# A change to a kernel

A Trainium2 kernel in Tile. Each change is traced through the code before it is run; then its result is given, and at the end why.

## The inputs

From the reference program:

~~~python
kernel_name = 'mk_sandwich_d1_jaxref_r8_fc04b2'
~~~

The reference program's inputs, by name, type and shape:

~~~text
L0_attn_hidden_states: float32 [4, 512, 256]
L0_attn_in_proj_w: float32 [1024, 256]
L0_attn_conv_w: float32 [512, 4]
L0_attn_conv_b: float32 [512]
L0_attn_x_proj_w: float32 [48, 512]
L0_attn_dt_proj_w: float32 [512, 16]
L0_attn_dt_proj_b: float32 [512]
L0_attn_A: float32 [512, 16]
L0_attn_D: float32 [512]
L0_attn_out_proj_w: float32 [256, 512]
L0_ffn_w_router: float32 [256, 16]
L0_ffn_we1: float32 [16, 256, 128]
L0_ffn_we3: float32 [16, 256, 128]
L0_ffn_we2: float32 [16, 128, 256]
L0_ffn_ws1: float32 [256, 512]
L0_ffn_ws3: float32 [256, 512]
L0_ffn_ws2: float32 [512, 256]
~~~

## The kernel

This version passes the check below. Parts that the changes do not touch are left out, as marked.

~~~python
from contextlib import ExitStack
import concourse.bass as bass
import concourse.tile as tile
from concourse import mybir
from concourse.bass import ts
from concourse.masks import make_identity
from concourse._compat import with_exitstack
F32 = mybir.dt.float32
AF = mybir.ActivationFunctionType
ALU = mybir.AluOpType
AX = mybir.AxisListType
P = 128
B, L, D = 4, 512, 256
DI = 512
NS = 16
R = 16
KC = 4
E, H, HS = 16, 128, 512
TOPK = 4
EPS = 1e-5
CD = D // P
CI = DI // P
U = 256
NU = U // P
UB = L // U
N = B * UB
SS = 4
CS = P // SS
SG = NS // SS
CG = P // CS
NJ = 2
CP = CG // NJ
CSL = SG * CP
SLOTS = CI * CSL
YS = 2 * CP
FR = 42
START = 16
CH = HS // H
EX = CH + E
EB = 2
NB = EX // EB
MS = R + 1 + 2 * NS
RINGS = dict(
    x=3, xr=2, xn=1, xn_t=3, xp=3, sig=2, xt=4, gate=2, ssm=2, dt=1, u=2, mv=6, rstd=6,
    tail=4, bt=2, ct=2, xg=2, rep=3, delta=3, h=3, dbx=3, hc=11, yg=2, o=1, xn2=1, xn_t2=2, lg=2,
    cw=2, cw_t=1, w13=3, w2=4, cwb=4, th=2, g=3, q=2, res=1, f=1, y=1, h1=1, h3=1, po=1,
)
SHIFTS = dict(
)
PATIENCE = dict(
)
GROUPS = dict(
    fA=(1, "x stats rstd norm transpose evict"),
    fB=(1, "pad0 in tail conv sigmoid silu xg0"),
    fC=(1, "x_proj ssm store_bc dt softplus inputs rep"),
    fD=(1, "gin gsig gate xg1"),
    exps=(SLOTS, "exps"),
# ... lines 58 to 76 left out
GROUP_OF = {kind: (g, per) for g, (per, kinds) in GROUPS.items() for kind in kinds.split()}
def shift_of(name):
    kind = name[0] + str(name[2]) if name[0] == "xg" else name[0]
    g, per = GROUP_OF[kind]
    n = name[1] // per
    return SHIFTS[g][n] if g in SHIFTS else 0.0, PATIENCE[g][n] if g in PATIENCE else 0.1
class Plan:
    ACROSS = {
# ... lines 85 to 90 left out
    OTHER = dict(PE=0.15, DVE=0.15, ACT=0.15, POOL=0.15, SP=0.1)
    LAND, RATE = 2.5, 250.0
    TILED, SWITCH = ("sum", "conv", "x_proj", "dt"), 0.1
    BUSY = dict(POOL=5.35, ACT=0.35, SP=6.0)
    def __init__(self, bufs):
        self.bufs, self.tasks, self.names, self.users = bufs, [], {}, {}
    def add(self, name, eng, dur, rank, fn, deps=(), alloc=(), uses=(), kb=0, done=None):
        shift, patience = shift_of(name)
        rank += shift
# ... lines 100 to 109 left out
    def order(self):
        free, landed, was_tiled = dict(self.BUSY), 0.0, False
        filled = {ring: [] for ring in self.bufs}
        waits = {}
        after = {}
# ... lines 115 to 120 left out
        def seen(d, t):
            across = self.ACROSS[d["eng"]]
            return d["done"] if d["done"] is not None else d["end"] + across.get(t["eng"], self.OTHER[d["eng"]])
        def start(t):
            at = free.get(t["eng"], 0.0)
            for d in t["deps"]:
                at = max(at, seen(d, t))
            for ring, _ in t["alloc"]:
                if len(filled[ring]) >= self.bufs[ring]:
                    for d in self.users[filled[ring][-self.bufs[ring]]]:
                        if "end" not in d:
                            return None
                        if d["eng"] != t["eng"]:
                            at = max(at, seen(d, t))
            return at
        while ready:
            first = [t for t in ready if t["done"] is not None]
            if first:
                t = first[0]
                at = 0.0
            else:
                can = [(at, t) for t in ready for at in (start(t),) if at is not None]
                soonest, t = min(can, key=lambda c: (c[0], c[1]["rank"]))
                at, t = min(
# ... lines 145 to 151 left out
            t["end"] = at + t["dur"]
            if t["eng"] == "PE":
                tiled = t["name"][0] in self.TILED
                t["end"] += self.SWITCH * (tiled != was_tiled)
                was_tiled = tiled
            if t["done"] is not None:
                t["end"] = t["done"]
            else:
                free[t["eng"]] = t["end"]
            if t["kb"] and t["done"] is None:
                landed = max(landed, t["end"]) + t["kb"] / self.RATE
                t["end"] = landed + self.LAND
            if t["done"] is None:
                out.append(t)
            for d in after.get(t["at"], ()):
                waits[d["at"]] -= 1
                if not waits[d["at"]]:
                    ready.append(d)
        left = [t["name"] for t in self.tasks if "end" not in t]
        assert not left, left[:20]
        return out
@with_exitstack
def mamba_then_moe(ctx: ExitStack, tc: tile.TileContext, a: dict, out: bass.AP):
    nc = tc.nc
    V, S, G, T = nc.vector, nc.scalar, nc.gpsimd, nc.tensor
    PSUM = bass.MemoryType.PSUM
    ctx.enter_context(tc.manual_schedule())
    const = ctx.enter_context(tc.tile_pool(name="const", bufs=1))
    stat = ctx.enter_context(tc.tile_pool(name="stat", bufs=6))
    work = ctx.enter_context(tc.tile_pool(name="work", bufs=1))
    dram = ctx.enter_context(tc.tile_pool(name="dram", bufs=N, space=bass.MemoryType.DRAM))
    ps_e = ctx.enter_context(tc.tile_pool(name="ps_e", bufs=RINGS["h"], space=PSUM))
    ps = ctx.enter_context(tc.tile_pool(name="ps", bufs=1, space=PSUM))
    x_in = a["x"].rearrange("b (h i p) d -> p (b h) i d", p=P, i=NU)
    out_v = out.rearrange("b (h i p) d -> p (b h) i d", p=P, i=NU)
    xs, xr = {}, {}
    def load_x(n, what=xs, nm="x"):
        what[n] = work.tile([P, NU, D], F32, name=nm, bufs=RINGS[nm])
        nc.sync.dma_start(out=what[n], in_=x_in[:, n])
    xs[0] = work.tile([P, NU, D], F32, name="x", bufs=3)
    nc.sync.dma_start(out=xs[0][:, 0], in_=x_in[:, 0, 0])
    nc.scalar.dma_start(out=xs[0][:, 1], in_=x_in[:, 0, 1])
    w_in = const.tile([P, CD, 2 * DI], F32, name="w_in")
    w_in_v = a["w_in"].rearrange("(k p) e -> p k e", p=P)
    nc.scalar.dma_start(out=w_in[:, :, 0:DI], in_=w_in_v[:, :, 0:DI])
    chan = const.tile([P, CI, KC + 2], F32, name="chan")
    nc.sync.dma_start(out=chan, in_=a["chan"].rearrange("(c p) k -> p c k", p=P))
    load_x(1)
    w_x = const.tile([P, CI, P // 2], F32, name="w_x")
    nc.sync.dma_start(out=w_x, in_=a["w_x"].rearrange("(c p) k -> p c k", p=P))
    one_row = const.tile([P, 1], F32, name="one_row")
    nc.sync.dma_start(out=one_row, in_=a["one_row"])
    w_dt = const.tile([P, DI], F32, name="w_dt")
    for h in range(2):
        nc.sync.dma_start(out=w_dt[h * P // 2 : h * P // 2 + R + 1, :], in_=a["w_dt"])
    a_rep = const.tile([P, CI, SG, CG], F32, name="a_rep")
    nc.sync.dma_start(out=a_rep, in_=a["a_rep"])
    nc.scalar.dma_start(out=w_in[:, :, DI:], in_=w_in_v[:, :, DI:])
    rsel = work.tile([P, CG, P], F32, name="w2", bufs=4)
    nc.sync.dma_start(out=rsel, in_=a["rsel"])
    load_x(2)
    w_out = const.tile([P, CI, D], F32, name="w_out")
    nc.sync.dma_start(out=w_out, in_=a["w_out"].rearrange("(c p) d -> p c d", p=P))
    w_r = const.tile([P, CD, E], F32, name="w_r")
    nc.sync.dma_start(out=w_r, in_=a["w_router"].rearrange("(k p) e -> p k e", p=P))
    ident = const.tile([P, P], F32, name="ident")
    make_identity(nc, ident)
    mhalf = const.tile([P, NU], F32, name="mhalf")
    G.memset(mhalf, -0.5)
    zero = const.tile([P, 1], F32, name="zero")
    G.memset(zero, 0.0)
    spare = const.tile([P, 1], F32, name="spare")
    S.activation(spare, zero, AF.Exp)
    def warm(n, bank):
        t = ps.tile([P, P], F32, name=bank)
        for _ in range(n):
            T.matmul(t, ident, ident, start=True, stop=True)
    warm(20, "f")
    sel = const.tile([P, CS], F32, name="sel")
    V.tensor_reduce(sel, ident.rearrange("p (m s) -> p m s", s=SS), AX.X, ALU.add)
    hb = const.tile([P, CI], F32, name="hb")
    V.tensor_scalar(hb, chan[:, :, KC], 0.5, None, ALU.mult)
    ident2 = const.tile([P, P // 2], F32, name="ident2")
    V.tensor_tensor(ident2, ident[:, : P // 2], ident[:, P // 2 :], ALU.add)
    taps = const.tile([P, CI, KC, P // 2], F32, name="taps")
    def make_taps():
        for c in range(CI):
            for k in range(KC):
                V.tensor_scalar_mul(taps[:, c, k, :], ident2, chan[:, c, k : k + 1])
    carry = const.tile([P, CI, SG, CG], F32, name="carry")
    conv_b = [chan[:, c, KC : KC + 1] for c in range(CI)]
    d_skip = [chan[:, c, KC + 1 : KC + 2] for c in range(CI)]
    def stats_of(t):
        st = stat.tile([P, 2, 3], F32, name="st", bufs=RINGS["mv"])
        V.bn_stats(st.rearrange("p i k -> p (i k)"), t.rearrange("p i d -> p d i"))
        return st
    def rstd_of(st, eps=EPS):
        rstd = stat.tile([P, NU], F32, name="rstd")
        off = stat.tile([P, NU], F32, name="off")
        G.tensor_scalar(rstd, st[:, :, 2], 1.0 / D, eps, ALU.mult, ALU.add)
        G.tensor_scalar(off, st[:, :, 1], -1.0, None, ALU.mult)
        G.tensor_tensor(rstd, rstd, mhalf, ALU.pow)
        G.tensor_tensor(off, off, rstd, ALU.mult)
        return off, rstd
    def normalize(dst, srcs, mr):
        for i, s in enumerate(srcs):
            S.activation(
                dst[:, i, :], s, AF.Identity, bias=mr[0][:, i : i + 1], scale=mr[1][:, i : i + 1]
            )
    def tiles_of(t):
        return [t[:, i, :] for i in range(NU)]
    plan = Plan(RINGS)
    add = plan.add
    live, q = {}, {}
    tails = {}
    for n in range(N):
        live[n] = {}
    reps, xgs, ygs, deltas, expo, dbxs, hcs, ys = {}, {}, {}, {}, {}, {}, {}, {}
    def ring(pool, shape, nm):
        return pool.tile(shape, F32, name=nm, bufs=RINGS[nm])
    def new_dram(n):
        u = live[n]
        u["xg"] = dram.tile([CI, P, 2, U], F32, name="xg")
        u["bc"] = dram.tile([2, SS, SG, U], F32, name="bc")
        u["rep"] = dram.tile([CI, P, 2, U], F32, name="rep")
    def to_xg(n, w, m, t):
        nc.sync.dma_start(out=live[n]["xg"][ts(m, 2), :, w].rearrange("j p t -> p j t"), in_=t)
    def to_rep(n, m, w, t):
        nc.sync.dma_start(out=live[n]["rep"][ts(m, 2), :, w].rearrange("j p t -> p j t"), in_=t)
    def in_parts(n, m, t):
        q["in", n, m] = t
        for j in range(2):
            for k in range(CD):
                T.matmul(
                    t[:, j, :], w_in[:, k, ts(2 * m + j, P)], q["xn_t", n][:, k, :],
                    start=k == 0, stop=k == CD - 1,
                )
                yield
    def in_proj(n, m, bank):
        for _ in in_parts(n, m, ps.tile([P, 2, U], F32, name=bank)):
            pass
    def conv(n, m, banks):
        t = q["conv", n, m] = [ps.tile([P, U], F32, name=b) for b in banks]
        q["sig", n, m] = ring(work, [P, 2, U], "sig")
        q["xt", n, m] = ring(work, [P, 2, U], "xt")
        half = [slice(r * P // 2, (r + 1) * P // 2) for r in range(2)]
        for k in range(KC):
            for j in range(2):
                for r in range(2):
                    T.matmul(
                        t[j][half[r ^ j], :], taps[half[r], 2 * m + j, k, :],
                        q["pad", n, m][half[r], j, k : k + U], start=k == 0, stop=k == KC - 1,
                    )
    def sigmoid(n, m):
        t = q["sig", n, m]
        for j in range(2):
            S.activation(
                t[:, j, :], q["conv", n, m][j], AF.Tanh,
                scale=0.5, bias=hb[:, 2 * m + j : 2 * m + j + 1],
            )
        S.activation(t, t, AF.Copy, scale=0.5, bias=0.5)
    def silu(n, m):
        t = q["xt", n, m]
        for j in range(2):
            V.scalar_tensor_tensor(
                t[:, j, :], q["conv", n, m][j], conv_b[2 * m + j], q["sig", n, m][:, j, :],
                ALU.add, ALU.mult,
            )
    def x_proj(n, bank, between=lambda c: None):
        t = q["x", n] = ps.tile([P, U // 2], F32, name=bank)
        q["ssm", n] = ring(work, [P, U // 2], "ssm")
        for c in range(CI):
            for h in range(2):
                T.matmul(
                    t[ts(h, P // 2), :], w_x[:, c, :], q["xt", n, c // 2][:, c % 2, ts(h, U // 2)],
                    start=c == 0, stop=c == CI - 1,
                )
            if c % 2:
                between(c)
    def ssm(n):
        S.activation(q["ssm", n], q["x", n], AF.Identity, bias=one_row)
    def store_bc(n):
        dst = live[n]["bc"].rearrange("w s g t -> (w s g) t")
        for h in range(2):
            src = q["ssm", n][h * P // 2 + R + 1 : h * P // 2 + MS, :]
            nc.sync.dma_start(out=dst[:, ts(h, U // 2)], in_=src)
    def dt_proj(n, banks):
        t = q["dt", n] = [ps.tile([P, CI, U // 2], F32, name=b) for b in banks]
        q["sp", n] = ring(work, [P, CI, U], "dt")
        for c in range(CI):
            for h in range(2):
                rows = slice(h * P // 2, h * P // 2 + R + 1)
                T.matmul(
                    t[h][:, c, :], w_dt[rows, ts(c, P)], q["ssm", n][rows, :], start=True, stop=True
                )
    def softplus(n):
        for h in range(2):
            S.activation(q["sp", n][:, :, ts(h, U // 2)], q["dt", n][h], AF.Softplus)
    def load_bc(n):
        for w, nm in enumerate(("bt", "ct")):
            t = live[n][nm] = ring(work, [P, SG, U], nm)
            src = live[n]["bc"][w].rearrange("s g t -> s (g t)").partition_broadcast(CS)
            nc.sync.dma_start(out=t.rearrange("p g t -> p (g t)"), in_=src)
    def load_rep(i):
        t = reps[i] = ring(work, [P, CG, 2, U], "rep")
        for g in range(CG):
            src = live[i // CI]["rep"][i % CI, ts(g, CS)].rearrange("p w t -> p (w t)")
            nc.sync.dma_start(
                out=t[:, g].rearrange("p w t -> p (w t)"),
                in_=src.unsqueeze(1).to_broadcast([CS, SS, 2 * U]),
            )
    def place(k):
        return k // SLOTS, k // CSL % CI, k // CP % SG, k % CP
    def exps(k):
        n, c, g, p = place(k)
        h = expo[k] = ps_e.tile([P, NJ, U], F32, name="h")
        dt = reps[n * CI + c]
        for j in range(NJ):
            m = NJ * p + j
            S.activation(h[:, j, :], dt[:, m, 0, :], AF.Exp, scale=a_rep[:, c, g, m : m + 1])
        for j in range(1, NJ):
            S.copy(h[:, j, 0:1], zero)
    def inputs_of(k, parts=1):
        n, c, g, _ = place(k)
        t = dbxs[k // CP] = ring(work, [P, CG, U], "dbx")
        bt = live[n]["bt"][:, g, :].unsqueeze(1).to_broadcast([P, CG, U])
        for i in range(parts):
            m = ts(i, CG // parts)
            G.tensor_tensor(t[:, m], reps[n * CI + c][:, m, 1, :], bt[:, m], ALU.mult)
        if n % UB:
            G.tensor_tensor(t[:, :, 0], t[:, :, 0], deltas[n * CI + c][:, g, :], ALU.add)
    def first():
        st = stats_of(xs[0])
        rstd = stat.tile([P, NU], F32, name="rstd")
        G.tensor_scalar(rstd, st[:, :, 2], 1.0 / D, EPS, ALU.mult, ALU.add)
        G.tensor_tensor(rstd, rstd, mhalf, ALU.pow)
        xn = ring(work, [P, NU, D], "xn")
        for i in range(NU):
            V.tensor_scalar(
                xn[:, i, :], xs[0][:, i, :], st[:, i, 1:2], rstd[:, i : i + 1],
                ALU.subtract, ALU.mult,
            )
        mr = rstd_of(stats_of(xs[1]))
        xn_t = q["xn_t", 0] = ring(work, [P, CD, U], "xn_t")
        for k, nm in enumerate(("f", "h1")):
            t = ps.tile([P, U], F32, name=nm)
            for i in range(NU):
                T.transpose(t[:, ts(i, P)], xn[:, i, ts(k, P)], ident)
            (V.tensor_copy if k else S.copy)(xn_t[:, k, :], t)
        make_taps()
        xn1 = ring(work, [P, NU, D], "o")
        normalize(xn1, tiles_of(xs[1]), mr)
        for m in range(2):
            in_proj(0, m, ("h3", "y")[m])
        for m in range(2):
            xp = q["pad", 0, m] = ring(work, [P, 2, KC - 1 + U], "xp")
            G.memset(xp[:, :, 0 : KC - 1], 0.0)
            copy = V.tensor_copy if m else S.copy
            copy(xp[:, :, KC - 1 :], q["in", 0, m])
            t = tails[1, m] = ring(stat, [P, 2, KC - 1], "tail")
            copy(t, q["in", 0, m][:, :, U - KC + 1 :])
        for m in range(2):
            conv(0, m, (("po", "f"), ("h1", "h3"))[m])
        t = ps_e.tile([P, CD, U], F32, name="h")
        for k in range(CD):
            for i in range(NU):
                T.transpose(t[:, k, ts(i, P)], xn1[:, i, ts(k, P)], ident)
        for m in range(2):
            sigmoid(0, m)
        silu(0, 0)
        q["xn_t", 1] = ring(work, [P, CD, U], "g")
        V.tensor_copy(q["xn_t", 1], t)
        silu(0, 1)
        parts = in_parts(1, 0, ps_e.tile([P, 2, U], F32, name="h"))
        for m in range(2):
            xp = q["pad", 1, m] = ring(work, [P, 2, KC - 1 + U], "xp")
            G.tensor_copy(xp[:, :, 0 : KC - 1], tails.pop((1, m)))
        def some(c):
            next(parts)
            warm(2, "f")
        S.activation(spare, zero, AF.Softplus)
        x_proj(0, "y", some)
        ssm(0)
        store_bc(0)
        rp = reps[0] = ring(work, [P, CG, 2, U], "rep")
        us = [ring(work, [P, 2, U], "u") for m in range(2)]
        dt_proj(0, ("po", "h1"))
        for _ in parts:
            pass
        softplus(0)
        V.tensor_copy(q["pad", 1, 0][:, :, KC - 1 :], q["in", 1, 0])
        dt = [q["sp", 0][:, ts(m, 2), :] for m in range(2)]
        load_bc(0)
        G.tensor_tensor(us[0][:, 0, :], dt[0][:, 0, :], q["xt", 0, 0][:, 0, :], ALU.mult)
        banks = iter("f h3 y po".split())
        spread = {}
        for h in range(2):
            for w, src in enumerate((dt[0][:, 0, :], us[0][:, 0, :])):
                t = spread[h, w] = ps.tile([P, 2, U], F32, name=next(banks))
                for j in range(2):
                    T.matmul(t[:, j, :], rsel[:, 2 * h + j, :], src, start=True, stop=True)
        for h in range(2):
            for w in range(2):
                V.tensor_copy(rp[:, ts(h, 2), w, :], spread[h, w])
        for i in range(2):
            exps(i)
        inputs_of(0, 2)
        G.tensor_tensor(us[0][:, 1, :], dt[0][:, 1, :], q["xt", 0, 0][:, 1, :], ALU.mult)
        for w, t in enumerate((dt, us)):
            nc.sync.dma_start(out=live[0]["rep"][1, :, w], in_=t[0][:, 1, :])
        load_rep(1)
        inputs_of(CP)
        G.tensor_tensor(us[1], dt[1], q["xt", 0, 1], ALU.mult)
        live[0]["dt and u"] = dt[1], us[1]
    for n in range(N):
        new_dram(n)
    first()
    def did(name, alloc=(), uses=(), eng="SP", end=0.0):
        add(name, eng, 0.0, -1.0, None, (), alloc, uses, done=end)
    did(("x", 0), [("x", ("x", 0))])
    for n in range(1, 3):
        did(("x", n), [("x", ("x", n))])
    did(("evict", 0), [("xn_t", ("xn_t", 0))], eng="ACT")
    for m in range(2):
        did(("tail", 0, m), [("tail", ("tail", 1, m))], eng="ACT")
        did(("silu", 0, m), [("xt", ("xt", 0, m))], eng="DVE")
        did(("inputs", 0, m), [("u", ("u", 0, m))], eng="POOL", end=5.35)
    did(("softplus", 0), [("dt", ("sp", 0))], eng="ACT")
    for w in range(2):
        did(("rep", 0, 0, w), (), [("sp", 0), ("u", 0, 0)], end=6.0)
        add(("rep", 0, 1, w), "SP", 0.6, 3.0 + w, lambda w=w: to_rep(0, 1, w, live[0]["dt and u"][w]),
            [("inputs", 0, 1)] if w else [], (), [("u", 0, 1) if w else ("sp", 0)], 256)
    for m in range(2):
        add(("xg", 0, 0, m), "SP", 0.9, 4.0 + m, lambda m=m: to_xg(0, 0, m, q["xt", 0, m]),
            (), (), [("xt", 0, m)], 256)
    did(("evict", 1), [("g", ("xn_t", 1))], eng="DVE")
    for m in range(2):
        did(("pad0", 1, m), [("xp", ("xp", 1, m))], [("tail", 1, m)], eng="POOL")
    did(("tail", 1, 0), (), [("xp", 1, 0)], eng="DVE")
    did(("bc", 0), [("bt", ("bt", 0)), ("ct", ("ct", 0))])
    for i in range(2):
        did(("reps", i), [("rep", ("rep", i))])
    for i in range(2):
        did(("exps", i), [("h", ("h", i))], [("rep", 0)], eng="ACT")
        did(("dbx", i), [("dbx", ("dbx", i))], [("rep", 0), ("bt", 0)], eng="POOL")
    HOME = {2: ("h1", "h3")}
    def front(n, at, over):
        banks = HOME.get(n, ("f", "h3"))
        bank = banks[0]
        count = [0]
        def rank():
            count[0] += 1
            return at + over * count[0] / 48
        def key(nm, *m):
            return (nm, n) + m
        def once(name, eng, dur, fn, deps=(), alloc=(), uses=(), kb=0):
            prev = (name[0], n - 1) + name[2:]
            deps = list(deps) + ([prev] if prev in plan.names else [])
            add(name, eng, dur, rank(), fn, deps, alloc, uses, kb)
        mine = {}
        def bank_of(m):
            return banks[m] if 0 < n < 4 else bank
        def banked(name, dur, fn, deps, uses, readers):
            once(name, "PE", dur, fn, deps, [(bank_of(name[2]), ("bank", name))], uses)
        if n > 1:
            if n > 2:
                once(key("x"), "SP", 0.5, lambda: load_x(n), (), [("x", key("x"))], (), 256)
            def stats():
                mine["mv"] = stats_of(xs[n])
            def rstd():
                mine["mr"] = rstd_of(mine["mv"])
            def norm():
                mine["xn"] = ring(work, [P, NU, D], "xn")
                normalize(mine["xn"], tiles_of(xs[n]), mine["mr"])
            def transpose():
                t = mine["t"] = ps.tile([P, CD, U], F32, name=bank)
                q["xn_t", n] = ring(work, [P, CD, U], "xn_t")
                for k in range(CD):
                    for i in range(NU):
                        T.transpose(t[:, k, ts(i, P)], mine["xn"][:, i, ts(k, P)], ident)
            def evict():
                S.copy(q["xn_t", n], mine["t"])
# ... lines 534 to 543 left out
        if n:
            def pad0(m):
                xp = q["pad", n, m] = ring(work, [P, 2, KC - 1 + U], "xp")
                if n % UB:
                    G.tensor_copy(xp[:, :, 0 : KC - 1], tails.pop((n, m)))
                else:
                    G.memset(xp[:, :, 0 : KC - 1], 0.0)
            def pad(m):
                S.copy(q["pad", n, m][:, :, KC - 1 :], q["in", n, m])
                if (n + 1) % UB:
                    t = tails[n + 1, m] = ring(stat, [P, 2, KC - 1], "tail")
                    S.copy(t, q["in", n, m][:, :, U - KC + 1 :])
# ... lines 556 to 568 left out
            for m in range(2):
                once(key("conv", m), "PE", 1.89, lambda m=m: conv(n, m, banks), [("tail", n, m)],
                     [(b, ("bank", key("conv", m), b)) for b in banks] + [("sig", key("sig", m)), ("xt", key("xt", m))],
                     [key("xp", m)])
                held = [("bank", key("conv", m), b) for b in banks]
                once(key("sigmoid", m), "ACT", 1.4, lambda m=m: sigmoid(n, m), [key("conv", m)],
                     (), held + [key("sig", m)])
                once(key("silu", m), "DVE", 0.78, lambda m=m: silu(n, m), [key("sigmoid", m)],
                     (), held + [key("sig", m), key("xt", m)])
                once(key("xg", 0, m), "SP", 0.6, lambda m=m: to_xg(n, 0, m, q["xt", n, m]),
                     [key("silu", m)], (), [key("xt", m)], 256)
            def inputs(m):
                t = mine["u", m] = ring(work, [P, 2, U], "u")
                G.tensor_tensor(t, q["sp", n][:, ts(m, 2), :], q["xt", n, m], ALU.mult)
            once(key("x_proj"), "PE", 1.02, lambda: x_proj(n, bank), [key("silu", 1), key("silu", 0)],
                 [(bank, ("bank", key("x_proj"))), ("ssm", key("ssm"))], [key("xt", 0), key("xt", 1)])
            once(key("ssm"), "ACT", 0.27, lambda: ssm(n), [key("x_proj")], (),
                 [("bank", key("x_proj")), key("ssm")])
            once(key("store_bc"), "SP", 0.4, lambda: store_bc(n), [key("ssm")], (), [key("ssm")], 32)
            held = [("bank", key("dt"), b) for b in banks]
            once(key("dt"), "PE", 1.09, lambda: dt_proj(n, banks), [key("ssm")],
                 [(b, ("bank", key("dt"), b)) for b in banks] + [("dt", key("sp"))], [key("ssm")])
            once(key("softplus"), "ACT", 3.55, lambda: softplus(n), [key("dt")], (), held + [key("sp")])
            for m in range(2):
                once(key("inputs", m), "POOL", 1.23, lambda m=m: inputs(m), [key("softplus")],
                     [("u", key("u", m))], [key("sp"), key("xt", m)])
                once(key("rep", m, 0), "SP", 0.6, lambda m=m: to_rep(n, m, 0, q["sp", n][:, ts(m, 2), :]),
                     [key("softplus")], (), [key("sp")], 256)
                once(key("rep", m, 1), "SP", 0.6, lambda m=m: to_rep(n, m, 1, mine["u", m]),
                     [key("inputs", m)], (), [key("u", m)], 256)
        def gate_in(m):
            in_proj(n, 2 + m, bank_of(m))
            mine["gsig", m] = ring(work, [P, 2, U], "sig")
            mine["gate", m] = ring(work, [P, 2, U], "gate")
        def gate_sigmoid(m):
            t = mine["gsig", m]
            S.activation(t, q["in", n, 2 + m], AF.Tanh, scale=0.5)
        def gate(m):
            V.scalar_tensor_tensor(
                mine["gate", m], mine["gsig", m], 1.0, q["in", n, 2 + m], ALU.add, ALU.mult
            )
        for m in range(2):
            once(key("gin", m), "PE", 1.73, lambda m=m: gate_in(m), [key("evict")],
                 [(bank_of(m), ("bank", key("gin", m))), ("sig", key("gsig", m)), ("gate", key("gate", m))],
                 [key("xn_t")])
            once(key("gsig", m), "ACT", 0.49, lambda m=m: gate_sigmoid(m), [key("gin", m)],
# ... lines 615 to 624 left out
    def decay0(i):
        t = deltas[i] = ring(stat, [P, SG, CG], "delta")
        dt0 = reps[i][:, :, 0, 0].unsqueeze(1).to_broadcast([P, SG, CG])
        G.tensor_tensor(t, a_rep[:, i % CI], dt0, ALU.mult)
    def decay1(i):
        S.activation(deltas[i], deltas[i], AF.Exp)
    def delta(i):
        G.tensor_tensor(deltas[i], deltas[i], carry[:, i % CI], ALU.mult)
    def scan(k):
        n, c, g, p = place(k)
        h, dbx = expo[k], dbxs[k // CP]
        flat = h.rearrange("p j t -> p (j t)")
        V.tensor_tensor_scan(
            flat, flat, dbx[:, ts(p, NJ), :].rearrange("p j t -> p (j t)"), 0.0, ALU.mult, ALU.add
        )
    def times_c(k):
        n, c, g, p = place(k)
        hc = hcs[k] = ring(work, [P, NJ, U], "hc")
        ct = live[n]["ct"][:, g, :].unsqueeze(1).to_broadcast([P, NJ, U])
        V.tensor_tensor(hc, expo[k], ct, ALU.mult)
    def keep(k):
        n, c, g, p = place(k)
        S.copy(carry[:, c, g, ts(p, NJ)], expo[k][:, :, U - 1])
    def sum_y(k0):
        for k in range(k0, k0 + YS):
            n, c, g, p = place(k)
            if k % CSL == 0:
                ys[n, c] = ps.tile([P, U], F32, name="y")
            for j in range(NJ):
                m = NJ * p + j
                T.matmul(
                    ys[n, c][m * CS : (m + 1) * CS, :], sel, hcs[k][:, j, :],
                    start=g == 0, stop=g == SG - 1,
                )
    def load_xg(i):
        xgs[i] = ring(work, [P, 2, U], "xg")
        nc.sync.dma_start(out=xgs[i], in_=live[i // CI]["xg"][i % CI])
    def close(n, c):
        xg = xgs[n * CI + c]
        V.scalar_tensor_tensor(xg[:, 0, :], xg[:, 0, :], d_skip[c], ys[n, c], ALU.mult, ALU.add)
    def gated_y(n, c):
        xg = xgs[n * CI + c]
        if c % 2 == 0:
            ygs[n, c // 2] = ring(work, [P, 2, U], "yg")
        G.tensor_tensor(ygs[n, c // 2][:, c % 2, :], xg[:, 0, :], xg[:, 1, :], ALU.mult)
    for k in range(N * SLOTS):
        n, c, g, p = place(k)
        i = n * CI + c
        if k % SLOTS == 0 and n:
            add(("bc", n), "SP", 1.2, k - 14, lambda n=n: load_bc(n), [("store_bc", n), ("bc", n - 1)],
                [("bt", ("bt", n)), ("ct", ("ct", n))], (), 1024)
        if k % CSL == 0:
            if i > 1:
# ... lines 678 to 694 left out
        if k % CP == 0 and d > 1:
            add(("dbx", d), "POOL", 2.58 if n % UB else 2.32, k - 3, lambda k=k: inputs_of(k),
                [("reps", i), ("bc", n), ("dbx", d - 1)] + ([("delta", i)] if n % UB else []),
                [("dbx", ("dbx", d))], [("rep", i), ("bt", n)] + ([("delta", i)] if n % UB else []))
        add(("scan", k), "DVE", 1.13, k, lambda k=k: scan(k), [("exps", k), ("dbx", d)], (),
            [("h", k), ("dbx", d)])
# ... lines 701 to 719 left out
    def chain(n):
        z = {}
        bank = "f" if n else "h1"
# ... lines 723 to 725 left out
        def step(nm, eng, dur, fn, deps=(), alloc=(), uses=(), kb=0):
            count[0] += 1
            prev = [(nm, n - 1)] if n else []
            add((nm, n), eng, dur, base + 0.05 * count[0], fn, list(deps) + prev, alloc, uses, kb)
        def own(nm):
            return (nm, n)
        def out_proj(h):
            if h == 0:
                z["o"] = ps.tile([P, NU, D], F32, name=bank)
            for i in range(NU):
                for c in range(2 * h, 2 * h + 2):
                    T.matmul(
                        z["o"][:, i, :], ygs[n, h][:, c % 2, ts(i, P)], w_out[:, c, :],
                        start=c == 0 and i == 0, stop=c == CI - 1, skip_group_check=True,
                    )
        def stats1():
            z["mv"] = stats_of(z["o"])
        def rstd1(eps):
            z["mr"] = rstd_of(z["mv"], eps)
        def norm1():
            z["on"] = ring(work, [P, NU, D], "o")
            normalize(z["on"], tiles_of(z["o"]), z["mr"])
        def add1():
            G.tensor_tensor(xr[n], xr[n], z["on"], ALU.add)
        def stats2():
            z["mv"] = stats_of(xr[n])
        def norm2():
            z["xn"] = ring(work, [P, NU, D], "xn2")
            normalize(z["xn"], tiles_of(xr[n]), z["mr"])
        def transpose():
            t = z["t"] = ps.tile([P, CD, U], F32, name=bank)
            r["xn_t"] = ring(work, [P, CD, U], "xn_t2")
            for k in range(CD):
                for i in range(NU):
                    T.transpose(t[:, k, ts(i, P)], z["xn"][:, i, ts(k, P)], ident)
        def evict():
            S.copy(r["xn_t"], z["t"])
        def router():
            t = z["r"] = ps.tile([P, NU, E], F32, name=bank)
            for i in range(NU):
                for k in range(CD):
                    T.matmul(
                        t[:, i, :], r["xn_t"][:, k, ts(i, P)], w_r[:, k, :],
                        start=k == 0, stop=k == CD - 1,
                    )
        def row(t):
            return t.unsqueeze(2).to_broadcast([P, NU, E])
        def pads():
            z["lg"] = ring(stat, [P, NU, E + TOPK], "lg")
            G.memset(z["lg"][:, :, E:], -1.0)
        def logits():
            z["red"] = stat.tile([P, NU], F32, name="red", bufs=2)
            V.tensor_reduce(z["red"], z["r"], AX.X, ALU.max, negate=True)
        def exp():
            for i in range(NU):
                S.activation(z["lg"][:, i, 0:E], z["r"][:, i, :], AF.Exp, bias=z["red"][:, i : i + 1])
        def choose():
            lg = z["lg"]
            top = stat.tile([P, NU, 8], F32, name="top", bufs=2)
            z["rest"] = stat.tile([P, NU, E + TOPK], F32, name="rest", bufs=2)
            for i in range(NU):
                V.max(top[:, i, :], lg[:, i, 0:E])
            V.memset(top[:, :, TOPK:], -1.0)
            for i in range(NU):
                V.match_replace(z["rest"][:, i, :], top[:, i, :], lg[:, i, :], 0.0)
        def chosen():
            z["cw"] = ring(stat, [P, NU, E], "cw")
            G.tensor_tensor(z["cw"], z["lg"][:, :, 0:E], z["rest"][:, :, 0:E], ALU.subtract)
        def total():
            z["sum"] = stat.tile([P, NU], F32, name="sum", bufs=2)
            V.tensor_reduce(z["sum"], z["cw"], AX.X, ALU.add)
            V.reciprocal(z["sum"], z["sum"])
        def share():
            G.tensor_tensor(z["cw"], z["cw"], row(z["sum"]), ALU.mult)
        def turn():
            t = z["w"] = ps.tile([P, U], F32, name=bank)
            for i in range(NU):
                T.transpose(t[0:E, ts(i, P)], z["cw"][:, i, :], ident)
        def weigh():
            z["cw_t"] = ring(work, [E, U], "cw_t")
            S.mul(z["cw_t"], z["w"][0:E, :], 0.5 * TOPK / (TOPK + 1))
        def store_cw():
            r["cw"] = dram.tile([E, U], F32, name="cwd")
            nc.sync.dma_start(out=r["cw"], in_=z["cw_t"])
        add(("xr", n), "SP", 0.5, base - 6, lambda: load_x(n, xr, "xr"),
            [("xr", n - 1)] if n else [], [("xr", own("xr"))], (), 256)
# ... lines 812 to 837 left out
    def load_w(i):
        weights[i] = ring(work, [P, EB, 2 * D], "w13")
        nc.sync.dma_start(out=weights[i], in_=a["w13"][i % NB])
    def load_w2(i):
        weights2[i] = ring(work, [P, EB, D], "w2")
        nc.sync.dma_start(out=weights2[i], in_=a["w2"][i % NB])
    def load_cw(i):
        n, m = divmod(i, NB)
        t = cws[i] = ring(work, [P, EB, U], "cwb")
        src = routed[n]["cw"][ts(m - CH // EB, EB), :].partition_broadcast(P)
        nc.sync.dma_start(out=t, in_=src)
    def hidden(i, w, nm):
        t = hid[i, w] = ps.tile([P, EB, U], F32, name=nm)
        x = routed[i // NB]["xn_t"]
        for j in range(EB):
            for k in range(CD):
                T.matmul(
                    t[:, j, :], weights[i][:, j, ts(CD * w + k, P)], x[:, k, :],
                    start=k == 0, stop=k == CD - 1,
                )
    def act(i):
        th = hid[i, "th"] = ring(work, [P, EB, U], "th")
        S.activation(th, hid[i, 0], AF.Tanh, scale=0.5)
        t = gs[i] = ring(work, [P, EB, U], "g")
        if i % NB < CH // EB:
            S.mul(t, hid[i, 0], 0.5 / (TOPK + 1))
        else:
            S.copy(t, hid[i, 0])
    def weighted(i):
        G.tensor_tensor(gs[i], gs[i], cws[i], ALU.mult)
    def gated(i):
        t = hid[i, "q"] = ring(work, [P, EB, U], "q")
        V.scalar_tensor_tensor(t, hid[i, "th"], 1.0, hid[i, 1], ALU.add, ALU.mult)
    def product(i):
        G.tensor_tensor(gs[i], gs[i], hid[i, "q"], ALU.mult)
    def down(i):
        n, m = divmod(i, NB)
        if m == 0:
            acc[n] = ps.tile([P, NU, D], F32, name="po")
        for j in range(EB):
            for t in range(NU):
                T.matmul(
                    acc[n][:, t, :], gs[i][:, j, ts(t, P)], weights2[i][:, j, :],
                    start=m == 0 and j == 0 and t == 0, stop=m == NB - 1 and j == EB - 1,
                    skip_group_check=True,
                )
    def experts(n):
        z = {}
        r = routed[n]
        for m in range(NB):
# ... lines 888 to 898 left out
            add(("act", i), "ACT", 0.96, at - 4, lambda i=i: act(i), [("h1", i)],
                [("th", ("th", i)), ("g", ("g", i))], [("h1b", i)])
            add(("h3", i), "PE", 1.73, at + 2 * third, lambda i=i: hidden(i, 1, "h3"),
                [("h1", i)] + before("h3"), [("h3", ("h3b", i))], [("xn_t2", n), ("w13", i)])
            add(("gated", i), "DVE", 0.595, at - 4, lambda i=i: gated(i), [("h3", i), ("act", i)],
                [("q", ("q", i))], [("th", i), ("h3b", i)])
            ready = [("gated", i)]
            if m >= CH // EB:
# ... lines 907 to 916 left out
        def finish():
            z["o"] = ring(work, [P, NU, D], "res")
            S.copy(z["o"], acc[n])
        def stats():
            z["mv"] = stats_of(z["o"])
        def rstd():
            z["mr"] = rstd_of(z["mv"])
        def norm():
            normalize(z["o"], tiles_of(z["o"]), z["mr"])
        def plus():
            G.tensor_tensor(z["o"], z["o"], xr[n], ALU.add)
        def store():
            nc.sync.dma_start(out=out_v[:, n], in_=z["o"])
        def last_rstd():
            st = z["mv"]
            z["rstd"] = stat.tile([P, NU], F32, name="rstd")
            G.tensor_scalar(z["rstd"], st[:, :, 2], 1.0 / D, EPS, ALU.mult, ALU.add)
            G.tensor_tensor(z["rstd"], z["rstd"], mhalf, ALU.pow)
        def last_norm():
            z["o"] = ring(work, [P, NU, D], "res")
            for i in range(NU):
                V.tensor_scalar(
                    z["o"][:, i, :], acc[n][:, i, :], z["mv"][:, i, 1:2], z["rstd"][:, i : i + 1],
                    ALU.subtract, ALU.mult,
                )
        def last_plus(i):
            G.tensor_tensor(z["o"][:, i, :], z["o"][:, i, :], xr[n][:, i, :], ALU.add)
        def last_store(i):
            (S if i else nc.sync).dma_start(out=out_v[:, n, i, :], in_=z["o"][:, i, :])
        at = SLOTS * (n + 2) + START
        if n == N - 1:
            z["o"] = None
            add(("fstats", n), "DVE", 0.6, at, lambda: z.update(mv=stats_of(acc[n])),
                [("down", n * NB + NB - 1)], [("mv", ("mv3", n))], [("po", n)])
            add(("frstd", n), "POOL", 0.95, at, last_rstd, [("fstats", n)],
                [("rstd", ("rstd3", n))], [("mv3", n)])
            add(("fnorm", n), "DVE", 0.65, at, last_norm, [("frstd", n)],
                [("res", ("res", n))], [("mv3", n), ("rstd3", n), ("po", n)])
            for i in range(NU):
                add(("fadd", n, i), "POOL", 0.62, at, lambda i=i: last_plus(i), [("fnorm", n)], (),
                    [("res", n), ("xr", n)])
                add(("fstore", n, i), "ACT" if i else "SP", 0.5, at, lambda i=i: last_store(i),
                    [("fadd", n, i)], (), [("res", n)], 128)
            return
        add(("fin", n), "ACT", 0.48, at - 4, finish, [("down", n * NB + NB - 1)], [("res", ("res", n))],
            [("po", n)])
        add(("fstats", n), "DVE", 0.61, at, stats, [("fin", n)], [("mv", ("mv3", n))], [("res", n)])
        add(("frstd", n), "POOL", 1.4, at, rstd, [("fstats", n)], [("rstd", ("rstd3", n))], [("mv3", n)])
        add(("fnorm", n), "ACT", 1.0, at, norm, [("frstd", n)], (), [("rstd3", n), ("res", n)])
        add(("fadd", n), "POOL", 1.23, at, plus, [("fnorm", n)], (), [("res", n), ("xr", n)])
        add(("fstore", n), "SP", 0.5, at, store, [("fadd", n)], (), [("res", n)], 256)
    for n in range(N):
        chain(n)
        experts(n)
    for t in plan.order():
        t["fn"]()
def kernel(**inputs):
    import numpy as np
    import concourse.bacc as bacc
    from concourse.bass_utils import run_bass_kernel_spmd
    v = {k: np.asarray(x) for k, x in inputs.items()}
    m, f = "L0_attn_", "L0_ffn_"
    order = np.arange(DI).reshape(CI, 2, P // 2)
    order[1::2] = order[1::2, ::-1]
    order = order.reshape(DI)
    w_in = v[m + "in_proj_w"]
    w_in = np.concatenate([w_in[:DI], w_in[DI:][order]])
    w_x = v[m + "x_proj_w"][:, order]
    arrays = {
        "x": v[m + "hidden_states"],
        "w_in": w_in.T,
        "w_x": np.concatenate(
            [w_x[:R], np.zeros((1, DI), np.float32)]
            + [w.reshape(SG, SS, DI).transpose(1, 0, 2).reshape(NS, DI)
               for w in (w_x[R : R + NS], w_x[R + NS :])]
            + [np.zeros((P // 2 - MS, DI), np.float32)]
        ).T,
        "one_row": np.tile(np.eye(P // 2, 1, -R, dtype=np.float32), (2, 1)),
        "w_dt": np.concatenate([v[m + "dt_proj_w"].T, v[m + "dt_proj_b"][None]])[:, order],
        "w_out": v[m + "out_proj_w"].T[order],
        "a_rep": v[m + "A"][order].reshape(CI, CG, CS, SG, SS).transpose(2, 4, 0, 3, 1).reshape(P, CI, SG, CG),
        "chan": np.concatenate(
            [
                v[m + "conv_w"],
                v[m + "conv_b"][order, None],
                v[m + "D"][order, None],
            ],
            axis=1,
        ),
    }
    p = np.arange(P)
    arrays["rsel"] = (
        np.arange(P)[:, None, None] == CS * np.arange(CG)[:, None] + p // SS
    ).astype(np.float32)
    arrays["w_router"] = v[f + "w_router"]
    def up(w, ws):
        w = np.concatenate([ws.reshape(D, CH, H).transpose(1, 0, 2), w])
        return w.reshape(EX, CD, P, H).transpose(0, 2, 1, 3).reshape(EX, P, CD * H)
    w13 = np.concatenate([up(v[f + "we1"], v[f + "ws1"]), up(v[f + "we3"], v[f + "ws3"])], axis=2)
    w2 = np.concatenate([v[f + "ws2"].reshape(CH, H, D), v[f + "we2"]])
    arrays["w13"] = w13.reshape(NB, EB, P, 2 * D).transpose(0, 2, 1, 3)
    arrays["w2"] = w2.reshape(NB, EB, P, D).transpose(0, 2, 1, 3)
    arrays = {k: np.ascontiguousarray(x) for k, x in arrays.items()}
    nc = bacc.Bacc("TRN2", target_bir_lowering=False, num_devices=1)
    aps = {
        k: nc.dram_tensor(f"in_{k}", x.shape, mybir.dt.from_np(x.dtype), kind="ExternalInput").ap()
        for k, x in arrays.items()
    }
    out = nc.dram_tensor("out_x", (B, L, D), F32, kind="ExternalOutput").ap()
    with tile.TileContext(nc) as tc:
        mamba_then_moe(tc, aps, out)
    r = run_bass_kernel_spmd(nc, [{f"in_{k}": x for k, x in arrays.items()}], core_ids=[0])
    return r.results[0]["out_x"]
~~~

## The check

Each version is built for the chip and then run in the instruction-level simulator with its race detector on. The run must end, and the outputs must be finite and agree with the reference within bounds. A version can fail by a data race, a semaphore race, a deadlock, NaN or inf, wrong values, a read of memory that it has not written, or a refusal by the build. The simulator fills memory that was never written with NaN and refuses most reads of bytes that still belong to an earlier tile. Tile gives a tile its slot at its first write; tiles of one tag take their slots in the order in which the code first writes them, while other ready work may be reordered; a deadlock over slots is found when the kernel is built. The race detector takes semaphore waits and drains, with what follows from them, as order. Queue order serves between TensorE's matmuls and transposes, except in the row-tile case below; on another engine it does not order a compute instruction's write after an earlier compute instruction's read, whatever the distance. It also counts as data races, when nothing orders them, two engines on one PSUM bank and 32-partition quadrant, reads included; two matmuls from different row tiles of one tiling mode into one bank and quadrant; and two Pool instructions in which different Q7 cores both read or both write the same 16 partitions, the cores being counted from each operand's start partition. A wait on an engine's compute instruction covers its earlier compute instructions. Most reads of SBUF or PSUM bytes last written under another tensor's name are refused, padding included.

## Change 1, to the kernel above

~~~diff
--- before.py
+++ after.py
@@ -209,6 +209,8 @@
     nc.scalar.dma_start(out=w_in[:, :, DI:], in_=w_in_v[:, :, DI:])
     rsel = work.tile([P, CG, P], F32, name="w2", bufs=4)
     nc.sync.dma_start(out=rsel, in_=a["rsel"])
+    bsel = work.tile([P, 2, P], F32, name="q", bufs=RINGS["q"])
+    nc.sync.dma_start(out=bsel, in_=a["bsel"])
     load_x(2)
     w_out = const.tile([P, CI, D], F32, name="w_out")
     nc.sync.dma_start(out=w_out, in_=a["w_out"].rearrange("(c p) d -> p c d", p=P))
@@ -371,10 +373,10 @@
             S.activation(h[:, j, :], dt[:, m, 0, :], AF.Exp, scale=a_rep[:, c, g, m : m + 1])
         for j in range(1, NJ):
             S.copy(h[:, j, 0:1], zero)
-    def inputs_of(k, parts=1):
+    def inputs_of(k, parts=1, b=None):
         n, c, g, _ = place(k)
         t = dbxs[k // CP] = ring(work, [P, CG, U], "dbx")
-        bt = live[n]["bt"][:, g, :].unsqueeze(1).to_broadcast([P, CG, U])
+        bt = (live[n]["bt"][:, g, :] if b is None else b).unsqueeze(1).to_broadcast([P, CG, U])
         for i in range(parts):
             m = ts(i, CG // parts)
             G.tensor_tensor(t[:, m], reps[n * CI + c][:, m, 1, :], bt[:, m], ALU.mult)
@@ -416,11 +418,15 @@
         for k in range(CD):
             for i in range(NU):
                 T.transpose(t[:, k, ts(i, P)], xn1[:, i, ts(k, P)], ident)
-        for m in range(2):
-            sigmoid(0, m)
+        sigmoid(0, 0)
         silu(0, 0)
         q["xn_t", 1] = ring(work, [P, CD, U], "g")
         V.tensor_copy(q["xn_t", 1], t)
+        sig = q["sig", 0, 1]
+        for j in range(2):
+            S.activation(sig[:, j, :], q["conv", 0, 1][j], AF.Tanh, scale=0.5, bias=hb[:, 2 + j : 3 + j])
+        V.tensor_scalar(sig[:, 0, :], sig[:, 0, :], 0.5, 0.5, ALU.mult, ALU.add)
+        S.activation(sig[:, 1, :], sig[:, 1, :], AF.Copy, scale=0.5, bias=0.5)
         silu(0, 1)
         parts = in_parts(1, 0, ps_e.tile([P, 2, U], F32, name="h"))
         for m in range(2):
@@ -438,6 +444,11 @@
         dt_proj(0, ("po", "h1"))
         for _ in parts:
             pass
+        b0 = ps.tile([P, U], F32, name="f")
+        for h in range(2):
+            T.matmul(b0[:, ts(h, U // 2)], bsel[:, h, :], q["ssm", 0], start=True, stop=True)
+        first_b = ring(work, [P, U], "th")
+        V.tensor_copy(first_b, b0)
         softplus(0)
         V.tensor_copy(q["pad", 1, 0][:, :, KC - 1 :], q["in", 1, 0])
         dt = [q["sp", 0][:, ts(m, 2), :] for m in range(2)]
@@ -455,7 +466,7 @@
                 V.tensor_copy(rp[:, ts(h, 2), w, :], spread[h, w])
         for i in range(2):
             exps(i)
-        inputs_of(0, 2)
+        inputs_of(0, 2, first_b)
         G.tensor_tensor(us[0][:, 1, :], dt[0][:, 1, :], q["xt", 0, 0][:, 1, :], ALU.mult)
         for w, t in enumerate((dt, us)):
             nc.sync.dma_start(out=live[0]["rep"][1, :, w], in_=t[0][:, 1, :])
@@ -1008,6 +1019,8 @@
     arrays["rsel"] = (
         np.arange(P)[:, None, None] == CS * np.arange(CG)[:, None] + p // SS
     ).astype(np.float32)
+    row = np.arange(P)[:, None, None] - (R + 1) - P // 2 * np.arange(2)[:, None]
+    arrays["bsel"] = (row == SG * (p % SS)).astype(np.float32)
     arrays["w_router"] = v[f + "w_router"]
     def up(w, ws):
         w = np.concatenate([ws.reshape(D, CH, H).transpose(1, 0, 2), w])
~~~

### Trace

1. The hunks, in order.
- H1: new tile `bsel` [128, 2, 128] fp32, pool `work`, tag "q", `bufs=RINGS["q"]` = 2, loaded on the SP queue.
- H2: `inputs_of` gains `b`, which replaces `live[n]["bt"][:, g, :]`.
- H3: `sigmoid(0, 1)` is inlined after `silu(0, 0)` and the `xn_t` copy. Tanh stays on ScalarE, the affine for j=0 goes to VectorE, for j=1 to ScalarE. It touches `q["sig", 0, 1]` and banks "h1", "h3".
- H4: `b0` [128, 256] in PSUM tag "f", two matmuls from `bsel` and `q["ssm", 0]`, and a VectorE copy to `first_b` [128, 256], tag "th" (2 slots).
- H5: `inputs_of(0, 2, first_b)`.
- H6: host array `bsel`.

2. Space. `bsel` is 2·128·4 = 1024 B per partition against 2·256·4 = 2048 B for `hid[i, "q"]`. `first_b` is 1024 B against 2048 B for `th`. `b0` is 1024 B of the 2 KiB bank "f". No tag grows, and both `bufs` values come from `RINGS`, as the other tiles of those tags take them.

3. Shape of `arrays["bsel"]`. `np.arange(P)[:, None, None]` is (128,1,1), and `P // 2 * np.arange(2)[:, None]` is (2,1) with values 0 and 64, so `row` is (128,2,1). Comparing with `SG * (p % SS)`, shape (128,), gives (128,2,128), matching the tile. `bsel[k, h, p]` = 1 where k = 17 + 64h + 4·(p % 4). For h=0 k is 17, 21, 25 or 29; for h=1 it is 81, 85, 89 or 93.

4. Does that select what `bt[:, 0, :]` held? `store_bc` copies `ssm` rows `h * P // 2 + R + 1 : h * P // 2 + MS` (17..48, 81..112) into `dst[(w s g), ts(h, 128)]`. For w=0 the row offset is s·4 + g. `load_bc` reads `bc[0]` as `s (g t)` with `partition_broadcast(CS)`, so 32 copies of 4 rows fill 128 partitions. `a_rep` uses `transpose(2, 4, 0, 3, 1)`, putting (CS, SS) on partitions, so s = p % 4, and `rsel` takes the channel as `p // SS`. Thus `bt[p, 0, 128h + t]` = `ssm[64h + 17 + 4(p % 4), t]`.
The matmul gives `b0[p, 128h + t]` = sum over k of `bsel[k, h, p]`·`ssm[k, t]`, the same element: p=0, h=0 reads row 17; p=6, h=1 reads row 89; p=127, h=1 reads row 93. `place(0)` gives g=0, which is the only group `first_b` serves. `inputs_of(CP)` with k=2 has g=1 and still uses `bt`.

5. The new matmul contracts over all 128 partitions of `ssm`, whereas earlier readers took rows 0..16, 17..48 and their +64 twins. Are rows 49..63 and 113..127 written and finite, given that 0·NaN is NaN? `x_proj` writes `t[ts(h, P // 2), :]` with `w_x[:, c, :]` of 64 columns, so both halves of 64 partitions are written. The host pads `w_x` with `np.zeros((P // 2 - MS, DI))`, 15 columns, so 16 + 1 + 32 + 15 = 64 and those rows are 0. `ssm(n)` writes the full tile: `S.activation(q["ssm", n], q["x", n], AF.Identity, bias=one_row)`, with `one_row` loaded as [128, 1]. All rows are finite and written under the name "ssm".

6. PSUM flags of `b0`. Both matmuls have `start=True, stop=True` on columns 0..127 and 128..255. The Trainium skill, "PSUM — Partial Sum Buffer", states that a first matmul clears the written-bits of the bank but not the data. Columns 0..127 therefore keep their values after the second matmul, and nothing accumulates. Operands are fp32 SBUF tiles starting at partition 0, K=128, M=128, N=128, all in one row tile.

7. Bank "f" over time (`ps` has one slot per tag). The order of first writes, after `warm(20, "f")` and the k=0 transpose tile of `first()`, is conv(0,0) j=1, `warm(2, "f")` at c=1, again at c=3, `b0`, then `spread[0, 0]`. The conv tile is last read by `silu(0, 0)`, and the warm tiles have no readers. `b0` is freed by `V.tensor_copy(first_b, b0)`, which needs the first "th" slot; no "th" tile precedes it in `first()`.
`spread[0, 0]` waits for that copy, which sits earlier in the VectorE stream and depends only on the `b0` matmuls, themselves after `ssm(0)`. No cycle forms. Could row tiles collide? `dt_proj` uses rows 0..16 and 64..80 but writes "po" and "h1", and `b0` is the only writer of "f" then. Its single reader is VectorE, while `softplus(0)` on ScalarE reads "po" and "h1".

8. Slots of "q" and "th", unknown to the plan. `bsel` takes the first "q" slot and is released after the two `b0` matmuls. `first_b` takes the first "th" slot and is released after the two Pool instructions of `inputs_of(0, 2, first_b)`. All these readers are issued in `first()`, before `for t in plan.order(): t["fn"]()`, and depend on nothing issued later. `gated(0)` and `act(0)` take the second slots; `gated(1)` and `act(1)` reuse the first ones after releases already issued. The add lines of `experts` are partly left out. The printed lines give no circular wait.

9. Pool reads in `inputs_of`. `first_b.unsqueeze(1).to_broadcast([P, CG, U])` has the form of the old [128, 256] slice. With `parts=2`, m covers 0..1 then 2..3. `first_b` is in SBUF, as GpSimd requires, starts at partition 0, and spans 128 partitions, so each core keeps its own 16 partitions in both instructions. The read follows the VectorE write of the same tile, a tracked dependency. n=0 skips the `deltas` branch.

10. H3 values. The old m=1 code used bias `hb[:, 2 * m + j]`, columns 2 and 3; the new `hb[:, 2 + j : 3 + j]` is the same. The old Copy computed 0.5·t + 0.5 over both j. Now `V.tensor_scalar(..., 0.5, 0.5, ALU.mult, ALU.add)` does j=0 and the Copy does j=1, each exactly once.

11. H3 order. ScalarE issues Tanh j=0 (reads "h1"), Tanh j=1 (reads "h3"), then Copy j=1. VectorE issues the `xn_t` copy from the `ps_e` tile, the tensor_scalar on SBUF, then `silu(0, 1)`. Can silu j=0 read "h1" while ScalarE does? It reads `sig[:, 0, :]`, written by the tensor_scalar, which waited on Tanh j=0, so the ScalarE read of "h1" is complete. Silu j=1 reads `sig[:, 1, :]`, written by the Copy, and a wait on it covers Tanh j=1 on "h3". Meanwhile `silu(0, 0)` reads "po" and "f", other banks than Tanh's. The two in-place affines touch disjoint bytes, 0..1023 and 1024..2047 per partition.

12. Removed waits. The first `inputs_of` no longer waits on `load_bc(0)`; it no longer reads `bt`, and `inputs_of(CP)` keeps that dependency. Moving `sigmoid(0, 1)` changes no tile creation, as `conv` makes the "sig" tiles. "h1" passes to `dt_proj` only after silu j=0 releases the conv tile.

13. Weighing. Values, space, slots and banks each closed on a printed line. The riskiest new access is the 128-partition read of `q["ssm", 0]` by the `b0` matmuls, closed by the full-tile write in `ssm(n)` and the zero padding of `w_x`. Next is the reuse of bank "f", closed by the copy into `first_b`. The version is expected to pass.

Verdict before the run: it passes the check (chance of passing: 88 in 100).

### Result

The version passed the check.

## Why change 1 passed

A near version failed with a data race:

~~~text
PsumBankConflict: PSUM bank conflict (core 0): PE WRITE(f_332) and the earlier PE WRITE(f_332) both use PSUM bank 3, partitions 0-31, and nothing orders them: the earlier instruction is PE instruction #93 and engine PE is only synchronized with PE instructions through #82. PSUM collision: two Tensor Engine matmuls from different row tiles (stationary operands at SBUF partitions 0 and 64, tiling mode 64x128) write the same PSUM bank quadrant (partitions 0-127 and 0-127) without ordering. The PE array runs different row tiles of one tiling mode concurrently; on trn2 this is NRT error 1004 (PSUM_COLLISION) at 4 or more fp32 columns per matmul and silently wrong sums at 1-2 columns.
[cut]
~~~

From that version to this one:

~~~diff
--- before.py
+++ after.py
@@ -210,5 +210,5 @@
     rsel = work.tile([P, CG, P], F32, name="w2", bufs=4)
     nc.sync.dma_start(out=rsel, in_=a["rsel"])
-    bsel = work.tile([P, P], F32, name="q", bufs=RINGS["q"])
+    bsel = work.tile([P, 2, P], F32, name="q", bufs=RINGS["q"])
     nc.sync.dma_start(out=bsel, in_=a["bsel"])
     load_x(2)
@@ -447,6 +447,5 @@
         b0 = ps.tile([P, U], F32, name="f")
         for h in range(2):
-            rows = slice(h * P // 2, h * P // 2 + MS)
-            T.matmul(b0[:, ts(h, U // 2)], bsel[rows, :], q["ssm", 0][rows, :], start=True, stop=True)
+            T.matmul(b0[:, ts(h, U // 2)], bsel[:, h, :], q["ssm", 0], start=True, stop=True)
         first_b = ring(work, [P, U], "th")
         V.tensor_copy(first_b, b0)
@@ -1021,6 +1020,6 @@
         np.arange(P)[:, None, None] == CS * np.arange(CG)[:, None] + p // SS
     ).astype(np.float32)
-    row = np.arange(P)[:, None] % (P // 2) - (R + 1)
-    arrays["bsel"] = ((row >= 0) & (row == SG * (p % SS))).astype(np.float32)
+    row = np.arange(P)[:, None, None] - (R + 1) - P // 2 * np.arange(2)[:, None]
+    arrays["bsel"] = (row == SG * (p % SS)).astype(np.float32)
     arrays["w_router"] = v[f + "w_router"]
     def up(w, ws):
~~~

The most fragile place is the pair of matmuls into `b0`: both write the one PSUM tile of tag "f", over partitions 0-127. The check counts two matmuls from different row tiles of one tiling mode into one bank and quadrant as a race when nothing orders them, and the Trainium skill, "PSUM — Partial Sum Buffer", states the same for the chip.

The near version sliced `bsel[rows, :]` and `q["ssm", 0][rows, :]` with `rows = slice(h * P // 2, h * P // 2 + MS)`, 49 rows from partitions 0 and 64. The message matches: two PE writes of `f_332`, stationary operands at partitions 0 and 64, tiling mode 64x128, bank 3, nothing ordering them. Disjoint columns do not help. Message and page agree.

The passing line, `T.matmul(b0[:, ts(h, U // 2)], bsel[:, h, :], q["ssm", 0], start=True, stop=True)`, contracts over all 128 partitions from partition 0 for both h, so there is one row tile and queue order serves. The zeros of `bsel` select the half: rows 17, 21, 25, 29 for h=0 and 81, 85, 89, 93 for h=1. That needs all of `ssm` finite, which `ssm(n)` and the zero padding of `w_x` give. `dt_proj` also slices rows at 0 and 64, but writes `t[h]`, one bank per h. A run on the chip: not run.

The trace in hindsight. The forecast was right. Step 6 decided it by finding both `b0` matmuls at partition 0 with K=128 in one row tile; step 5 closed the full-tile read this requires. Step 13 ranked that read as riskiest, while the near version failed on the row tiles.

One loose phrase, step 7: "which sits earlier in the VectorE stream". It holds for the copy against the VectorE copies that read `spread`; `spread[0, 0]` itself is written by TensorE matmuls, which wait for the copy to release bank "f". No cycle forms.

Step 8 rested partly on left-out add lines of `experts`, so step 13 overstated in saying that slots closed on a printed line. Step 4 assumed the layout of `partition_broadcast(CS)`. The pass settles the slots.

To carry over. When a change adds matmuls whose operands start at different SBUF partitions, check that different row tiles of one tiling mode do not write one PSUM bank and quadrant with nothing ordering them, since disjoint columns of one bank and quadrant still collide. Where a full 128-row contraction with a zero-filled selector is used instead, check that every row of the moving operand is written and finite.
